# Reordered weight-folding prologue with its own PSUM banks and split weight-load semaphores, and a separate first-image schedule for the V projection and next-image statistics

A Trainium2 kernel in raw Bass, reviewed for correctness before it was run.

## The reference

~~~python
import numpy as np
import jax
import jax.numpy as jnp
def _softmax(x, axis=-1):
    return jax.nn.softmax(x, axis=axis)
def _gelu(x):
    return jax.nn.gelu(x, approximate=True)
def _silu(x):
    return jax.nn.silu(x)
def _sigmoid(x):
    return jax.nn.sigmoid(x)
def _layernorm(x, axis=-1, eps=1e-5):
    m = jnp.mean(x, axis=axis, keepdims=True)
    v = jnp.var(x, axis=axis, keepdims=True)
    return (x - m) / jnp.sqrt(v + eps)
def _scatter_add(tgt, idx, src, axis=0):
    return tgt.at[idx].add(src)
def _segment_sum(src, seg, n):
    return jax.ops.segment_sum(src, seg, n)
kernel_name = 'mk_conv_preact_d1_conv_nhwc256_868303'
def setup_inputs(seed: int = 0):
    np.random.seed(seed)
    _w = jnp.asarray
    def _rec_inputs():
        import jax
        import jax.numpy as jnp
        _gk = jax.random.key(seed)
        x = 7.22e-05 + 1 * jax.random.normal(jax.random.fold_in(_gk, 1), (32, 32, 32, 256), jnp.float32)
        return x
    x = _rec_inputs()
    def _L0_conv_setup():
        import jax, jax.numpy as jnp
        import numpy as np
        C = 256
        key = jax.random.key(seed)
        ks = jax.random.split(key, 9)
        B, H, W = (32, 32, 32)
        s = C ** (-0.5)
        inputs = jax.random.normal(ks[0], (B, H, W, C), jnp.float32)
        Wq = jax.random.normal(ks[1], (C, C), jnp.float32) * s
        Wk = jax.random.normal(ks[2], (C, C), jnp.float32) * s
        Wv = jax.random.normal(ks[3], (C, C), jnp.float32) * s
        Wo = jax.random.normal(ks[4], (C, C), jnp.float32) * s
        bq = jnp.zeros((C,), jnp.float32)
        bk = jnp.zeros((C,), jnp.float32)
        bv = jnp.zeros((C,), jnp.float32)
        bo = jnp.zeros((C,), jnp.float32)
        return {'inputs': inputs, 'Wq': Wq, 'bq': bq, 'Wk': Wk, 'bk': bk, 'Wv': Wv, 'bv': bv, 'Wo': Wo, 'bo': bo}
    _L0_conv_all = _L0_conv_setup()
    _L0_conv_in = {k: v for k, v in _L0_conv_all.items() if k in ('Wq', 'bq', 'Wk', 'bk', 'Wv', 'bv', 'Wo', 'bo', )}
    del _L0_conv_all
    return {
        "x": x,
        "L0_conv_Wq": _L0_conv_in["Wq"],
        "L0_conv_bq": _L0_conv_in["bq"],
        "L0_conv_Wk": _L0_conv_in["Wk"],
        "L0_conv_bk": _L0_conv_in["bk"],
        "L0_conv_Wv": _L0_conv_in["Wv"],
        "L0_conv_bv": _L0_conv_in["bv"],
        "L0_conv_Wo": _L0_conv_in["Wo"],
        "L0_conv_bo": _L0_conv_in["bo"],
    }
def reference(x, L0_conv_Wq, L0_conv_bq, L0_conv_Wk, L0_conv_bk, L0_conv_Wv, L0_conv_bv, L0_conv_Wo, L0_conv_bo):
    import jax
    import jax.numpy as jnp
    def _L0_conv_ref(inputs, Wq, bq, Wk, bk, Wv, bv, Wo, bo):
        import jax, jax.numpy as jnp
        import numpy as np
        C = 256
        B, H, W, c = inputs.shape
        scale = jnp.float32(c) ** (-0.5)
        x = inputs.reshape(B, H * W, c)
        q = x @ Wq + bq
        k = x @ Wk + bk
        v = x @ Wv + bv
        scores = jnp.einsum('bnc,bmc->bnm', q, k) * scale
        attn = jax.nn.softmax(scores, axis=-1)
        attended = jnp.einsum('bnm,bmc->bnc', attn, v)
        out = attended @ Wo + bo
        return out.reshape(B, H, W, c)
    def _gn(v, G=32, eps=1e-5):
        B_, H_, W_, C_ = v.shape
        g = v.reshape(B_, H_, W_, G, C_ // G)
        m = jnp.mean(g, axis=(1, 2, 4), keepdims=True)
        s = jnp.var(g, axis=(1, 2, 4), keepdims=True)
        return ((g - m) / jnp.sqrt(s + eps)).reshape(v.shape)
    def _ln_c(v, eps=1e-6):
        m = jnp.mean(v, axis=-1, keepdims=True)
        s = jnp.var(v, axis=-1, keepdims=True)
        return (v - m) / jnp.sqrt(s + eps)
    def _ln_t(v, eps=1e-5):
        m = jnp.mean(v, axis=-1, keepdims=True)
        s = jnp.var(v, axis=-1, keepdims=True)
        return (v - m) / jnp.sqrt(s + eps)
    def _to_tokens(v):
        B_, H_, W_, C_ = v.shape
        return v.reshape(B_, H_ * W_, C_)
    def _from_tokens(t, like):
        return t.reshape(like.shape)
    x = x + _L0_conv_ref(_gn(x), L0_conv_Wq, L0_conv_bq, L0_conv_Wk, L0_conv_bk, L0_conv_Wv, L0_conv_bv, L0_conv_Wo, L0_conv_bo)
    return x
_drawn_inputs = setup_inputs
def setup_inputs(seed=0):
    import zlib
    import numpy as np
    out = dict(_drawn_inputs(seed))
    spreads = {'L0_conv_bq': (0.0, 0.8),
     'L0_conv_bk': (0.0, 0.8),
     'L0_conv_bv': (0.0, 0.1),
     'L0_conv_bo': (0.0, 0.1)}
    factors = {}
    for name, (base, spread) in spreads.items():
        noise = np.random.default_rng([zlib.crc32(name.encode()), seed]).standard_normal(out[name].shape)
        drawn = base * np.exp(spread * noise) if base else spread * noise
        out[name] = jnp.asarray(drawn.astype(out[name].dtype))
    for name, factor in factors.items():
        out[name] = (out[name] * factor).astype(out[name].dtype)
    return out
~~~

## The kernel before

This version passed the check below.

~~~python
from contextlib import ExitStack
import concourse.bass as bass
from concourse import mybir
F32 = mybir.dt.float32
F32R = mybir.dt.float32r
ALU = mybir.AluOpType
ACT = mybir.ActivationFunctionType
AX_X = mybir.AxisListType.X
P = 128
GROUPS = 32
EPS = 1e-5
def attention_kernel(nc, x, x_turned, wq, bq, wk, bk, wv, bv, wo, bo, out):
    B, H, W, C = x.shape
    N = H * W
    T = N // P
    K = C // P
    CH = 2
    Q = N // CH
    TQ = Q // P
    GC = C // GROUPS
    PIECE = 2
    NP = T // PIECE
    SQ = 32
    NQ = P // SQ
    QB = Q // SQ
    SB = 4
    VC = C + 2
    SCALE = float(C) ** -0.5
    x_v = x.rearrange("b h w c -> b (h w) c").rearrange("b (p t) c -> b p t c", t=T)
    out_v = out.rearrange("b h w c -> b (h w) c").rearrange("b (p t) c -> b p t c", t=T)
    with ExitStack() as ctx:
        def sb(name, shape, dt=F32):
            return ctx.enter_context(nc.sbuf_tensor(name, shape, dt))
        def sem(name):
            return ctx.enter_context(nc.semaphore(name))
        def banks(name, n):
            return [ctx.enter_context(nc.psum_tensor(f"{name}{i}", [P, 512], F32)) for i in range(n)]
        ps_s = banks("ps_s", SB)
        ps_o = banks("ps_o", TQ)
        ps_g = [ps_o[0], ps_o[1], ps_s[2], ps_s[3]]
        ps_stat = [ps_o[2], ps_o[3]]
        ps_w = [ps_o[0], ps_o[1]]
        ident = sb("ident", [P, P])
        group_mean = sb("group_mean", [P, P])
        ones = sb("ones", [P, P])
        minus_half = sb("minus_half", [P, K])
        a_hi = sb("a_hi", [P, K, C], F32R)
        a_lo = sb("a_lo", [P, K, C], F32R)
        vo_hi = sb("vo_hi", [P, K, C], F32R)
        vo_lo = sb("vo_lo", [P, K, C], F32R)
        g_bias = sb("g_bias", [P, K])
        out_bias = sb("out_bias", [P, C])
        x_res = sb("x_res", [P, T, C])
        x_t = sb("x_t", [P, K, N])
        h_hi = sb("h_hi", [P, K, N], F32R)
        h_lo = sb("h_lo", [P, K, N], F32R)
        g_hi = sb("g_hi", [P, K, N], F32R)
        g_lo = sb("g_lo", [P, K, N], F32R)
        v_hi = sb("v_hi", [P, T, VC], F32R)
        v_lo = sb("v_lo", [P, T, C], F32R)
        bn_parts = sb("bn_parts", [P, K, 2, 6])
        chan = sb("chan", [P, K, 2])
        g_mean = sb("g_mean", [P, K])
        dev = sb("dev", [P, K])
        dev2 = sb("dev2", [P, K])
        spread = sb("spread", [P, K])
        g_var = sb("g_var", [P, K])
        rstd = sb("rstd", [P, K])
        s_buf = [sb(f"s_buf{c}", [P, T, Q]) for c in range(CH)]
        p_hi = [sb(f"p_hi{c}", [P, T, Q], F32R) for c in range(CH)]
        p_lo = [sb(f"p_lo{c}", [P, T, Q], F32R) for c in range(CH)]
        top2 = sb("top2", [P, 2, Q])
        top_turned = sb("top_turned", [P, Q])
        part_max = sb("part_max", [P, QB])
        parts = sb("parts", [SQ, NQ, QB])
        query_max = sb("query_max", [P, QB])
        row_max = sb("row_max", [P, Q])
        rden = sb("rden", [P, T])
        o_buf = [sb(f"o_buf{c}", [P, TQ, C]) for c in range(CH)]
        raw = s_buf[1][:, 0:4, :].rearrange("p w (k n) -> p w k n", k=K)
        turned = s_buf[1][:, 4:7, :].rearrange("p w (k n) -> p w k n", k=K)
        tail = s_buf[1][:, 7, :]
        bq_col, bv_col = tail[:, 0:K], tail[:, K:2 * K]
        bo_row = tail[0:1, 8:8 + C]
        bv_wide = o_buf[1][:, 0, 0:K * P].rearrange("p (k n) -> p k n", k=K)
        w_in = sem("w_in")
        const_step = sem("const_step")
        w_turned_ps = sem("w_turned_ps")
        w_turned = sem("w_turned")
        bv_ready = sem("bv_ready")
        fold_ps = sem("fold_ps")
        fold_hi = sem("fold_hi")
        fold_done = sem("fold_done")
        x_landed = [sem(f"x_landed{c}") for c in range(CH)]
        xt_landed = [sem(f"xt_landed{k}") for k in range(K)]
        xres_ready = sem("xres_ready")
        bn_done = sem("bn_done")
        chan_done = sem("chan_done")
        mean_ps = sem("mean_ps")
        small_step = sem("small_step")
        spread_done = sem("spread_done")
        var_ps = sem("var_ps")
        var_done = sem("var_done")
        rstd_done = sem("rstd_done")
        h_done = sem("h_done")
        h_hi_done = sem("h_hi_done")
        h_lo_done = sem("h_lo_done")
        g_ps = sem("g_ps")
        g_hi_done = sem("g_hi_done")
        g_lo_done = sem("g_lo_done")
        v_ps = sem("v_ps")
        v_hi_done = sem("v_hi_done")
        v_lo_done = sem("v_lo_done")
        s_ps = sem("s_ps")
        s_out = sem("s_out")
        top_step = sem("top_step")
        top_turned_done = sem("top_turned_done")
        part_max_done = sem("part_max_done")
        parts_gathered = sem("parts_gathered")
        query_max_done = sem("query_max_done")
        row_max_done = sem("row_max_done")
        diff_done = sem("diff_done")
        p_hi_done = sem("p_hi_done")
        p_done = sem("p_done")
        p_lo_done = sem("p_lo_done")
        o_ps = sem("o_ps")
        rden_done = sem("rden_done")
        o_out = sem("o_out")
        stored = [sem(f"stored{c}") for c in range(CH)]
        block = ctx.enter_context(nc.Block())
        def after(eng, semaphore, value):
            if not isinstance(value, int) or value > 0:
                eng.wait_ge(semaphore, value)
        def images(eng, body):
            body(0, True, False)
            with eng.Fori(1, B - 1) as b:
                body(b, False, False)
            body(B - 1, False, True)
        @block.sync
        def _(sp):
            def load_turned(b):
                after(sp, h_lo_done, b * 2)
                for k in range(K):
                    sp.dma_start(x_t[:, k, :], x_turned[b, k * P:(k + 1) * P, :]).then_inc(xt_landed[k], 16)
            def load_rows(b, c):
                sp.dma_start(x_res[:, c * TQ:(c + 1) * TQ, :],
                             x_v[b, :, c * TQ:(c + 1) * TQ, :]).then_inc(x_landed[c], 16)
            def rows_final(b, c):
                after(sp, o_out, b * 8 + (4 * c + 4))
            def store(b, c):
                sp.dma_start(out_v[b, :, c * TQ:(c + 1) * TQ, :], o_buf[c][:]).then_inc(stored[c], 16)
            load_turned(0)
            for n, w in enumerate((wq, wk, wv, wo)):
                sp.dma_start(raw[:, n, :, :], w.rearrange("(k p) n -> p k n", p=P)).then_inc(w_in, 16)
            with nc.allow_non_contiguous_dma(reason="two short vectors, once"):
                sp.dma_start(bq_col, bq.rearrange("(k p) -> p k", p=P)).then_inc(w_in, 16)
                sp.dma_start(bv_col, bv.rearrange("(k p) -> p k", p=P)).then_inc(w_in, 16)
            sp.dma_start(bo_row, bo.rearrange("(a n) -> a n", a=1)).then_inc(w_in, 16)
            load_rows(0, 0)
            def body(b, first, last):
                if not last:
                    load_turned(b + 1)
                if not first:
                    rows_final(b - 1, 1)
                load_rows(b, 1)
                if not first:
                    store(b - 1, 1)
                rows_final(b, 0)
                if not last:
                    load_rows(b + 1, 0)
                store(b, 0)
            images(sp, body)
            rows_final(B - 1, 1)
            store(B - 1, 1)
            after(sp, stored[0], 16 * B)
            after(sp, stored[1], 16 * B)
        @block.gpsimd
        def _(pool):
            pool.memset(ident[:], 0.0).then_inc(const_step, 1)
            pool.memset(group_mean[:], 1.0 / GC).then_inc(const_step, 1)
            pool.memset(ones[:], 1.0).then_inc(const_step, 1)
            pool.memset(minus_half[:], -0.5).then_inc(const_step, 1)
            pool.memset(v_hi[:, :, C:C + 1].bitcast(F32), 1.0).then_inc(const_step, 1)
            pool.memset(v_hi[:, :, C + 1:VC].bitcast(F32), 0.0).then_inc(const_step, 1)
            pool.wait_ge(const_step, 6)
            pool.affine_select(out=ident[:], in_=ident[:], compare_op=ALU.not_equal, fill=1.0, base=0,
                               pattern=[[-1, P]], channel_multiplier=1).then_inc(const_step, 1)
            blocks = group_mean[:].rearrange("p (g c) -> p g c", c=GC)
            pool.affine_select(out=blocks, in_=blocks, compare_op=ALU.is_ge, fill=0.0, base=0,
                               pattern=[[-GC, P // GC], [0, GC]], channel_multiplier=1).then_inc(const_step, 1)
            pool.wait_ge(const_step, 8)
            pool.affine_select(out=blocks, in_=blocks, compare_op=ALU.is_ge, fill=0.0, base=GC - 1,
                               pattern=[[GC, P // GC], [0, GC]], channel_multiplier=-1).then_inc(const_step, 1)
            def residual(b, c):
                after(pool, x_landed[c], b * 16 + 16)
                rows = x_res[:, c * TQ:(c + 1) * TQ, :]
                pool.tensor_tensor(rows, rows, out_bias[:].unsqueeze(1).broadcast_to([P, TQ, C]),
                                   ALU.add).then_inc(xres_ready, 1)
            def inverse_std(b):
                pool.wait_ge(var_done, b + 1)
                pool.tensor_tensor(rstd[:], g_var[:], minus_half[:], ALU.pow).then_inc(rstd_done, 1)
            inverse_std(0)
            pool.wait_ge(fold_done, 4)
            residual(0, 0)
            def body(b, first, last):
                residual(b, 1)
                if not last:
                    inverse_std(b + 1)
                    residual(b + 1, 0)
            images(pool, body)
        @block.scalar
        def _(act):
            def h_parts(b):
                after(act, s_ps, b * 16)
                for k in range(K):
                    act.wait_ge(h_done, b * 2 + (k + 1))
                    nc.scalar.activation(h_hi[:, k, :], x_t[:, k, :], ACT.Copy).then_inc(h_hi_done, 1)
            def g_part(b, i):
                act.wait_ge(g_ps, b * 4 + (i + 1))
                c, k = i // 2, i % 2
                nc.scalar.activation(g_hi[:, k, c * Q:(c + 1) * Q], ps_g[i][:], ACT.Identity,
                                     bias=g_bias[:, k:k + 1]).then_inc(g_hi_done, 1)
            def v_part(b, i):
                act.wait_ge(v_ps, b * 4 + (i + 1))
                nc.scalar.activation(v_hi[:, 2 * i:2 * i + 2, 0:C], ps_g[i][:].rearrange("p (t n) -> p t n", t=2),
                                     ACT.Copy).then_inc(v_hi_done, 1)
            def scores_out(b, c, m):
                after(act, p_lo_done, b * 8 + (4 * c + m // PIECE + 1 - 8))
                act.wait_ge(s_ps, b * 16 + (8 * c + m + 1))
                nc.scalar.activation(s_buf[c][:, m, :], ps_s[(8 * c + m) % SB][:], ACT.Copy).then_inc(s_out, 1)
            def exponentials_hi(b, c, i):
                rows = slice(i * PIECE, (i + 1) * PIECE)
                if i == 0:
                    after(act, o_ps, b * 8 + (4 * c + 4 - 8))
                act.wait_ge(diff_done, b * 8 + (4 * c + i + 1))
                nc.scalar.activation(p_hi[c][:, rows, :], s_buf[c][:, rows, :], ACT.Exp,
                                     scale=SCALE).then_inc(p_hi_done, 1)
            def exponentials(b, c, i):
                piece = s_buf[c][:, i * PIECE:(i + 1) * PIECE, :]
                nc.scalar.activation(piece, piece, ACT.Exp, scale=SCALE).then_inc(p_done, 1)
            h_parts(0)
            act.wait_ge(fold_ps, 1)
            nc.scalar.activation(a_hi[:], ps_w[0][:].rearrange("p (k n) -> p k n", k=K), ACT.Copy).then_inc(fold_hi, 1)
            act.wait_ge(fold_ps, 2)
            nc.scalar.activation(vo_hi[:], ps_w[1][:].rearrange("p (k n) -> p k n", k=K), ACT.Copy).then_inc(fold_hi, 1)
            act.wait_ge(fold_done, 3)
            for i in range(4):
                g_part(0, i)
            def softmax_beside(b, c, project):
                for i in range(NP - 1):
                    exponentials_hi(b, c, i)
                    if i == 1:
                        project(2)
                    exponentials(b, c, i)
                    if i == 0:
                        project(0)
                        project(1)
                    elif i == 1:
                        project(3)
            def last_exponentials(b, c):
                exponentials_hi(b, c, NP - 1)
                exponentials(b, c, NP - 1)
            def body(b, first, last):
                scores_out(b, 0, 0)
                if not first:
                    last_exponentials(b - 1, 1)
                for m in range(1, T):
                    scores_out(b, 0, m)
                softmax_beside(b, 0, lambda i: v_part(b, i))
                scores_out(b, 1, 0)
                last_exponentials(b, 0)
                for m in range(1, T):
                    scores_out(b, 1, m)
                if not last:
                    h_parts(b + 1)
                softmax_beside(b, 1, (lambda i: None) if last else (lambda i: g_part(b + 1, i)))
            images(act, body)
            last_exponentials(B - 1, 1)
        @block.vector
        def _(dve):
            def channel_stats(b):
                for i in range(4):
                    h, k = i // 2, i % 2
                    if h == 0:
                        dve.wait_ge(xt_landed[k], b * 16 + 16)
                    nc.vector.bn_stats(bn_parts[:, k, h, :], x_t[:, k, h * Q:(h + 1) * Q]).then_inc(bn_done, 1)
            def channel_sums(b):
                for k in range(K):
                    nc.vector.bn_aggr(chan[:, k, :], bn_parts[:, k, :, :]).then_inc(chan_done, 1)
            def group_spread(b):
                dve.wait_ge(mean_ps, b + 1)
                nc.vector.tensor_copy(g_mean[:], ps_stat[0][:, 0:K]).then_inc(small_step, 1)
                dve.wait_ge(small_step, b * 3 + 1)
                nc.vector.tensor_tensor(dev[:], chan[:, :, 0], g_mean[:], ALU.subtract).then_inc(small_step, 1)
                dve.wait_ge(small_step, b * 3 + 2)
                nc.vector.tensor_tensor(dev2[:], dev[:], dev[:], ALU.mult).then_inc(small_step, 1)
                dve.wait_ge(small_step, b * 3 + 3)
                nc.vector.tensor_tensor(spread[:], chan[:, :, 1], dev2[:], ALU.add).then_inc(spread_done, 1)
            def group_variance(b):
                dve.wait_ge(var_ps, b + 1)
                nc.vector.tensor_scalar(g_var[:], ps_stat[1][:, 0:K], EPS, None, ALU.add).then_inc(var_done, 1)
            def normalise(b):
                dve.wait_ge(rstd_done, b + 1)
                for k in range(K):
                    nc.vector.tensor_scalar(x_t[:, k, :], x_t[:, k, :], g_mean[:, k:k + 1], rstd[:, k:k + 1],
                                            ALU.subtract, ALU.mult).then_inc(h_done, 1)
            def h_rest(b, k):
                dve.wait_ge(h_hi_done, b * 2 + (k + 1))
                nc.vector.tensor_tensor(h_lo[:, k, :], x_t[:, k, :], h_hi[:, k, :].bitcast(F32),
                                        ALU.subtract).then_inc(h_lo_done, 1)
            def g_rest(b, i):
                c, k = i // 2, i % 2
                cols = slice(c * Q, (c + 1) * Q)
                dve.wait_ge(g_hi_done, b * 4 + (i + 1))
                nc.vector.scalar_tensor_tensor(out=g_lo[:, k, cols], in0=ps_g[i][:], scalar=g_bias[:, k:k + 1],
                                               in1=g_hi[:, k, cols].bitcast(F32), op0=ALU.add,
                                               op1=ALU.subtract).then_inc(g_lo_done, 1)
            def v_rest(b, i):
                dve.wait_ge(v_hi_done, b * 4 + (i + 1))
                nc.vector.tensor_tensor(v_lo[:, 2 * i:2 * i + 2, :], ps_g[i][:].rearrange("p (t n) -> p t n", t=2),
                                        v_hi[:, 2 * i:2 * i + 2, 0:C].bitcast(F32), ALU.subtract).then_inc(v_lo_done, 1)
            def maxima(b, c, step):
                s, top = s_buf[c], top2[:, 0, :]
                left, right, to, tiles = ((s[:, 0:2, :], s[:, 2:4, :], top2[:], 4),
                                          (top2[:], s[:, 4:6, :], top2[:], 6),
                                          (top, top2[:, 1, :], top, 6),
                                          (top, s[:, 6, :], top, 7),
                                          (top, s[:, 7, :], top, 8))[step]
                if step:
                    dve.wait_ge(top_step, b * 10 + (5 * c + step))
                dve.wait_ge(s_out, b * 16 + (8 * c + tiles))
                nc.vector.tensor_tensor(to, left, right, ALU.max).then_inc(top_step, 1)
            def part_maxima(b, c):
                dve.wait_ge(top_step, b * 10 + (5 * c + 5))
                nc.vector.transpose(top_turned[:], top2[:, 0, :]).then_inc(top_turned_done, 1)
                dve.wait_ge(top_turned_done, b * 2 + (c + 1))
                nc.vector.tensor_reduce(part_max[:], top_turned[:].rearrange("p (i k) -> p i k", k=SQ), AX_X,
                                        ALU.max).then_inc(part_max_done, 1)
            def query_maxima(b, c):
                dve.wait_ge(part_max_done, b * 2 + (c + 1))
                for a in range(NQ):
                    nc.vector.tensor_copy(parts[:, a, :], part_max[a * SQ:(a + 1) * SQ, :]).then_inc(parts_gathered, 1)
                dve.wait_ge(parts_gathered, (b * 2 + (c + 1)) * NQ)
                for a in range(NQ):
                    nc.vector.tensor_reduce(query_max[a * SQ:(a + 1) * SQ, :], parts[:].rearrange("p a i -> p i a"),
                                            AX_X, ALU.max).then_inc(query_max_done, 1)
            def row_maxima(b, c):
                dve.wait_ge(query_max_done, (b * 2 + (c + 1)) * NQ)
                nc.vector.transpose(row_max[:].rearrange("p (i k) -> p i k", k=SQ),
                                    query_max[:].unsqueeze(2).broadcast_to([P, QB, SQ])).then_inc(row_max_done, 1)
            def difference(b, c, i):
                piece = s_buf[c][:, i * PIECE:(i + 1) * PIECE, :]
                if i == 0:
                    dve.wait_ge(row_max_done, b * 2 + (c + 1))
                nc.vector.tensor_tensor(piece, piece, row_max[:].unsqueeze(1).broadcast_to([P, PIECE, Q]),
                                        ALU.subtract).then_inc(diff_done, 1)
            def p_rest(b, c, i):
                rows = slice(i * PIECE, (i + 1) * PIECE)
                if i == 0:
                    after(dve, o_ps, b * 8 + (4 * c + 4 - 8))
                dve.wait_ge(p_done, b * 8 + (4 * c + i + 1))
                nc.vector.tensor_tensor(p_lo[c][:, rows, :], s_buf[c][:, rows, :], p_hi[c][:, rows, :].bitcast(F32),
                                        ALU.subtract).then_inc(p_lo_done, 1)
            def finish(b, c, j):
                t = c * TQ + j
                dve.wait_ge(o_ps, b * 8 + (4 * c + j + 1))
                nc.vector.reciprocal(rden[:, t:t + 1], ps_o[j][:, C:C + 1]).then_inc(rden_done, 1)
                if j == 0:
                    dve.wait_ge(xres_ready, b * 2 + (c + 1))
                    after(dve, stored[c], b * 16)
                dve.wait_ge(rden_done, b * 8 + (4 * c + j + 1))
                nc.vector.scalar_tensor_tensor(out=o_buf[c][:, j, :], in0=ps_o[j][:, 0:C], scalar=rden[:, t:t + 1],
                                               in1=x_res[:, t, :], op0=ALU.mult, op1=ALU.add).then_inc(o_out, 1)
            channel_stats(0)
            dve.wait_ge(bn_done, 4)
            channel_sums(0)
            for n in range(3):
                dve.wait_ge(w_turned_ps, n + 1)
                nc.vector.tensor_copy(turned[:, n, :, :],
                                      ps_w[n % 2][:].rearrange("p (k n) -> p k n", k=K)).then_inc(w_turned, 1)
            group_spread(0)
            dve.wait_ge(w_in, 16 * 7)
            dve.wait_ge(const_step, 9)
            for j in range(K):
                nc.vector.tensor_scalar(bv_wide[:, j, :], ones[:], bv_col[:, j:j + 1], None, ALU.mult).then_inc(bv_ready, 1)
            group_variance(0)
            normalise(0)
            for k in range(K):
                h_rest(0, k)
            for n, (hi, lo) in enumerate(((a_hi, a_lo), (vo_hi, vo_lo))):
                dve.wait_ge(fold_hi, n + 1)
                nc.vector.tensor_tensor(lo[:], ps_w[n][:].rearrange("p (k n) -> p k n", k=K),
                                        hi[:].bitcast(F32), ALU.subtract).then_inc(fold_done, 1)
            dve.wait_ge(fold_ps, 3)
            nc.vector.tensor_copy(g_bias[:], ps_w[0][:, 0:K]).then_inc(fold_done, 1)
            dve.wait_ge(fold_ps, 4)
            nc.vector.tensor_copy(out_bias[:], ps_w[1][:, 0:C]).then_inc(fold_done, 1)
            for i in range(4):
                g_rest(0, i)
            def softmax_beside(b, c, finish_tile, h_next, project, next_stats, next_sums):
                part_maxima(b, c)
                finish_tile(0)
                query_maxima(b, c)
                finish_tile(1)
                row_maxima(b, c)
                h_next(0)
                h_next(1)
                difference(b, c, 0)
                difference(b, c, 1)
                finish_tile(2)
                difference(b, c, 2)
                next_stats()
                project(0)
                next_sums()
                finish_tile(3)
                project(1)
                p_rest(b, c, 0)
                project(2)
                difference(b, c, 3)
                project(3)
                p_rest(b, c, 1)
                p_rest(b, c, 2)
                p_rest(b, c, 3)
            def body(b, first, last):
                def next_stats():
                    if not last:
                        channel_stats(b + 1)
                        dve.wait_ge(bn_done, b * 4 + 8)
                for step in range(5):
                    maxima(b, 0, step)
                softmax_beside(b, 0, (lambda j: None) if first else (lambda j: finish(b - 1, 1, j)),
                               lambda k: None, lambda i: v_rest(b, i),
                               next_stats, (lambda: None) if last else (lambda: channel_sums(b + 1)))
                if not last:
                    group_spread(b + 1)
                maxima(b, 1, 0)
                maxima(b, 1, 1)
                if not last:
                    group_variance(b + 1)
                maxima(b, 1, 2)
                if not last:
                    normalise(b + 1)
                maxima(b, 1, 3)
                maxima(b, 1, 4)
                softmax_beside(b, 1, lambda j: finish(b, 0, j), (lambda k: None) if last else (lambda k: h_rest(b + 1, k)),
                               (lambda i: None) if last else (lambda i: g_rest(b + 1, i)), lambda: None, lambda: None)
            images(dve, body)
            for j in range(TQ):
                finish(B - 1, 1, j)
        @block.tensor
        def _(pe):
            def product(ps, pairs, sem_done, start=True, stop=True):
                for n, (stationary, moving) in enumerate(pairs):
                    last = nc.tensor.matmul(ps, stationary, moving, start=start and n == 0,
                                            stop=stop and n == len(pairs) - 1)
                if sem_done is not None:
                    last.then_inc(sem_done, 1)
            pe.wait_ge(w_in, 16 * 7)
            pe.wait_ge(const_step, 9)
            for n in range(3):
                if n >= 2:
                    pe.wait_ge(w_turned, n - 1)
                for j in range(K):
                    for k in range(K):
                        last = nc.tensor.transpose(ps_w[n % 2][:, j * C + k * P:j * C + (k + 1) * P],
                                                   raw[:, n, k, j * P:(j + 1) * P], ident[:])
                last.then_inc(w_turned_ps, 1)
            wq_t, wk_t, wv_t = (turned[:, n, :, :] for n in range(3))
            wo_sb = raw[:, 3, :, :]
            def fold(n, left_t, right):
                for k in range(K):
                    product(ps_w[n][:, k * C:(k + 1) * C],
                            [(left_t[:, j, k * P:(k + 1) * P], right[:, j, :]) for j in range(K)],
                            fold_ps if k == K - 1 else None)
            def mean_of_groups(b):
                pe.wait_ge(chan_done, b * 2 + 2)
                after(pe, o_out, b * 8 - 8)
                product(ps_stat[0][:, 0:K], [(group_mean[:], chan[:, :, 0])], mean_ps)
            def variance_of_groups(b):
                pe.wait_ge(spread_done, b + 1)
                after(pe, o_out, b * 8 - 8)
                product(ps_stat[1][:, 0:K], [(group_mean[:], spread[:])], var_ps)
            def project_g(b):
                pe.wait_ge(h_hi_done, b * 2 + 2)
                pe.wait_ge(h_lo_done, b * 2 + 2)
                for i in range(4):
                    c, k = i // 2, i % 2
                    if i < 2:
                        after(pe, o_out, b * 8 + (i + 1 - 8))
                    elif i == 2:
                        after(pe, s_out, b * 16)
                    rows, cols = slice(k * P, (k + 1) * P), slice(c * Q, (c + 1) * Q)
                    product(ps_g[i][:], [(a[:, kk, rows], h[:, kk, cols]) for kk in range(K)
                                             for a, h in ((a_hi, h_hi), (a_hi, h_lo), (a_lo, h_hi))], g_ps)
            def project_v(b):
                for i in range(4):
                    if i < 2:
                        after(pe, o_out, b * 8 + (i + 1 - 4))
                    elif i == 2:
                        pe.wait_ge(s_out, b * 16 + 8)
                    for tt in range(2):
                        cols = slice((2 * i + tt) * P, (2 * i + tt + 1) * P)
                        product(ps_g[i][:, tt * C:(tt + 1) * C],
                                [(h[:, kk, cols], w[:, kk, :]) for kk in range(K)
                                 for h, w in ((h_hi, vo_hi), (h_hi, vo_lo), (h_lo, vo_hi))],
                                v_ps if tt == 1 else None)
            def scores(b, c, m):
                if m == 0:
                    pe.wait_ge(g_lo_done, b * 4 + (2 * c + 2))
                if m in (2, 3):
                    pe.wait_ge(v_lo_done if c else g_lo_done, b * 4 + (m + 1))
                after(pe, s_out, b * 16 + (8 * c + m + 1 - SB))
                rows, cols = slice(m * P, (m + 1) * P), slice(c * Q, (c + 1) * Q)
                product(ps_s[(8 * c + m) % SB][:], [(h[:, kk, rows], g[:, kk, cols]) for kk in range(K)
                                                    for h, g in ((h_hi, g_hi), (h_hi, g_lo), (h_lo, g_hi))], s_ps)
            def attend(b, c, j, last_image=False):
                if j == 0:
                    pe.wait_ge(v_lo_done, b * 4 + 4)
                if j >= 2:
                    after(pe, o_out, b * 8 + (4 * c + j + 1 - 4))
                    if c == 0 and not last_image:
                        pe.wait_ge((spread_done, var_done)[j - 2], b + 2)
                ps, cols = ps_o[j], slice(j * P, (j + 1) * P)
                for m in range(T):
                    if j == 0 and m % PIECE == 0:
                        pe.wait_ge(p_lo_done, b * 8 + (4 * c + m // PIECE + 1))
                    nc.tensor.matmul(ps[:, 0:VC], p_hi[c][:, m, cols], v_hi[:, m, :], start=m == 0, stop=False)
                    nc.tensor.matmul(ps[:, 0:C], p_hi[c][:, m, cols], v_lo[:, m, :], start=False, stop=False)
                    last = nc.tensor.matmul(ps[:, 0:VC], p_lo[c][:, m, cols], v_hi[:, m, :], start=False,
                                            stop=m == T - 1)
                last.then_inc(o_ps, 1)
            mean_of_groups(0)
            pe.wait_ge(w_turned, 3)
            fold(0, wq_t, wk_t)
            variance_of_groups(0)
            fold(1, wv_t, wo_sb)
            pe.wait_ge(fold_done, 1)
            for k in range(K):
                product(ps_w[0][:, k:k + 1], [(wk_t[:, j, k * P:(k + 1) * P], bq_col[:, j:j + 1]) for j in range(K)],
                        fold_ps if k == K - 1 else None)
            pe.wait_ge(fold_done, 2)
            pe.wait_ge(bv_ready, K)
            product(ps_w[1][:, 0:C], [(bv_wide[:, j, :], wo_sb[:, j, :]) for j in range(K)]
                    + [(ones[0:1, :], bo_row)], fold_ps)
            pe.wait_ge(fold_done, 4)
            project_g(0)
            def body(b, first, last):
                for m in range(T):
                    scores(b, 0, m)
                if not first:
                    for j in range(TQ):
                        attend(b - 1, 1, j)
                project_v(b)
                for m in range(T):
                    scores(b, 1, m)
                    if m == 1 and not last:
                        mean_of_groups(b + 1)
                    if m == 5 and not last:
                        variance_of_groups(b + 1)
                for j in range(TQ):
                    attend(b, 0, j, last)
                if not last:
                    project_g(b + 1)
            images(pe, body)
            for j in range(TQ):
                attend(B - 1, 1, j)
_INS = ['x'] + [f'L0_conv_{n}' for n in ('Wq', 'bq', 'Wk', 'bk', 'Wv', 'bv', 'Wo', 'bo')]
_OUTS = [((32, 32, 32, 256), 'float32')]
def kernel(**inputs):
    import numpy as _np
    import concourse.bacc as _bacc
    from concourse import mybir as _mybir
    from concourse.bass_utils import run_bass_kernel_spmd as _run
    nc = _bacc.Bacc("TRN2", target_bir_lowering=False, num_devices=1)
    arrays, args = {}, []
    for name in _INS:
        a = _np.ascontiguousarray(inputs[name])
        arrays[f"in_{name}_dram"] = a
        args.append(nc.dram_tensor(f"in_{name}_dram", a.shape, _mybir.dt.from_np(a.dtype), kind="ExternalInput").ap())
    for i, (shape, dtype) in enumerate(_OUTS):
        dt = _mybir.dt.from_np(_np.dtype(dtype))
        args.append(nc.dram_tensor(f"out_{i}_dram", shape, dt, kind="ExternalOutput").ap())
    B, H, W, C = arrays["in_x_dram"].shape
    x_turned = arrays["in_x_dram"].reshape(B, P, H * W // P, C).transpose(0, 3, 2, 1).reshape(B, C, H * W)
    arrays["in_x_turned_dram"] = _np.ascontiguousarray(x_turned)
    turned = nc.dram_tensor("in_x_turned_dram", x_turned.shape, _mybir.dt.float32, kind="ExternalInput").ap()
    attention_kernel(nc, args[0], turned, *args[1:])
    r = _run(nc, [arrays], core_ids=[0])
    got = tuple(r.results[0][f"out_{i}_dram"] for i in range(len(_OUTS)))
    return got[0]
~~~

## The change

The change shortens the start of the kernel. Wq, Wk and bq are loaded first under their own semaphore. Each transposed or folded weight product gets its own PSUM bank, so the query-key fold, the group statistics and the value-output fold can overlap and the first g projection can start sooner. In the first image, which has no previous image to finish, the vector and scalar engines split V and take the next image's statistics before the softmax instead of between its pieces. The steady-state loop and the last image keep their order.

~~~diff
--- before.py
+++ after.py
@@ -38,9 +38,10 @@
         ps_s = banks("ps_s", SB)
         ps_o = banks("ps_o", TQ)
         ps_g = [ps_o[0], ps_o[1], ps_s[2], ps_s[3]]
         ps_stat = [ps_o[2], ps_o[3]]
-        ps_w = [ps_o[0], ps_o[1]]
+        ps_turn = [ps_o[0], ps_o[1], ps_s[2]]
+        ps_a, ps_vo, ps_gb, ps_ob = ps_s[0], ps_s[1], ps_s[3], ps_stat[1]
         ident = sb("ident", [P, P])
         group_mean = sb("group_mean", [P, P])
         ones = sb("ones", [P, P])
         minus_half = sb("minus_half", [P, K])
@@ -82,9 +83,10 @@
         tail = s_buf[1][:, 7, :]
         bq_col, bv_col = tail[:, 0:K], tail[:, K:2 * K]
         bo_row = tail[0:1, 8:8 + C]
         bv_wide = o_buf[1][:, 0, 0:K * P].rearrange("p (k n) -> p k n", k=K)
-        w_in = sem("w_in")
+        wqk_in = sem("wqk_in")
+        wvo_in = sem("wvo_in")
         const_step = sem("const_step")
         w_turned_ps = sem("w_turned_ps")
         w_turned = sem("w_turned")
         bv_ready = sem("bv_ready")
@@ -130,8 +132,10 @@
         block = ctx.enter_context(nc.Block())
         def after(eng, semaphore, value):
             if not isinstance(value, int) or value > 0:
                 eng.wait_ge(semaphore, value)
+        def nothing(*_):
+            pass
         def images(eng, body):
             body(0, True, False)
             with eng.Fori(1, B - 1) as b:
                 body(b, False, False)
@@ -148,15 +152,20 @@
             def rows_final(b, c):
                 after(sp, o_out, b * 8 + (4 * c + 4))
             def store(b, c):
                 sp.dma_start(out_v[b, :, c * TQ:(c + 1) * TQ, :], o_buf[c][:]).then_inc(stored[c], 16)
+            def load_weight(n, w, landed):
+                sp.dma_start(raw[:, n, :, :], w.rearrange("(k p) n -> p k n", p=P)).then_inc(landed, 16)
+            load_weight(0, wq, wqk_in)
+            load_weight(1, wk, wqk_in)
+            with nc.allow_non_contiguous_dma(reason="a short vector, once"):
+                sp.dma_start(bq_col, bq.rearrange("(k p) -> p k", p=P)).then_inc(wqk_in, 16)
             load_turned(0)
-            for n, w in enumerate((wq, wk, wv, wo)):
-                sp.dma_start(raw[:, n, :, :], w.rearrange("(k p) n -> p k n", p=P)).then_inc(w_in, 16)
-            with nc.allow_non_contiguous_dma(reason="two short vectors, once"):
-                sp.dma_start(bq_col, bq.rearrange("(k p) -> p k", p=P)).then_inc(w_in, 16)
-                sp.dma_start(bv_col, bv.rearrange("(k p) -> p k", p=P)).then_inc(w_in, 16)
-            sp.dma_start(bo_row, bo.rearrange("(a n) -> a n", a=1)).then_inc(w_in, 16)
+            load_weight(2, wv, wvo_in)
+            load_weight(3, wo, wvo_in)
+            with nc.allow_non_contiguous_dma(reason="a short vector, once"):
+                sp.dma_start(bv_col, bv.rearrange("(k p) -> p k", p=P)).then_inc(wvo_in, 16)
+            sp.dma_start(bo_row, bo.rearrange("(a n) -> a n", a=1)).then_inc(wvo_in, 16)
             load_rows(0, 0)
             def body(b, first, last):
                 if not last:
                     load_turned(b + 1)
@@ -237,14 +246,14 @@
                                      scale=SCALE).then_inc(p_hi_done, 1)
             def exponentials(b, c, i):
                 piece = s_buf[c][:, i * PIECE:(i + 1) * PIECE, :]
                 nc.scalar.activation(piece, piece, ACT.Exp, scale=SCALE).then_inc(p_done, 1)
+            act.wait_ge(fold_ps, 1)
+            nc.scalar.activation(a_hi[:], ps_a[:].rearrange("p (k n) -> p k n", k=K), ACT.Copy).then_inc(fold_hi, 1)
             h_parts(0)
-            act.wait_ge(fold_ps, 1)
-            nc.scalar.activation(a_hi[:], ps_w[0][:].rearrange("p (k n) -> p k n", k=K), ACT.Copy).then_inc(fold_hi, 1)
-            act.wait_ge(fold_ps, 2)
-            nc.scalar.activation(vo_hi[:], ps_w[1][:].rearrange("p (k n) -> p k n", k=K), ACT.Copy).then_inc(fold_hi, 1)
-            act.wait_ge(fold_done, 3)
+            act.wait_ge(fold_ps, 3)
+            nc.scalar.activation(vo_hi[:], ps_vo[:].rearrange("p (k n) -> p k n", k=K), ACT.Copy).then_inc(fold_hi, 1)
+            act.wait_ge(fold_done, 2)
             for i in range(4):
                 g_part(0, i)
             def softmax_beside(b, c, project):
                 for i in range(NP - 1):
@@ -265,16 +274,19 @@
                 if not first:
                     last_exponentials(b - 1, 1)
                 for m in range(1, T):
                     scores_out(b, 0, m)
-                softmax_beside(b, 0, lambda i: v_part(b, i))
+                if first:
+                    for i in range(4):
+                        v_part(b, i)
+                softmax_beside(b, 0, nothing if first else (lambda i: v_part(b, i)))
                 scores_out(b, 1, 0)
                 last_exponentials(b, 0)
                 for m in range(1, T):
                     scores_out(b, 1, m)
                 if not last:
                     h_parts(b + 1)
-                softmax_beside(b, 1, (lambda i: None) if last else (lambda i: g_part(b + 1, i)))
+                softmax_beside(b, 1, nothing if last else (lambda i: g_part(b + 1, i)))
             images(act, body)
             last_exponentials(B - 1, 1)
         @block.vector
         def _(dve):
@@ -370,32 +382,37 @@
                     after(dve, stored[c], b * 16)
                 dve.wait_ge(rden_done, b * 8 + (4 * c + j + 1))
                 nc.vector.scalar_tensor_tensor(out=o_buf[c][:, j, :], in0=ps_o[j][:, 0:C], scalar=rden[:, t:t + 1],
                                                in1=x_res[:, t, :], op0=ALU.mult, op1=ALU.add).then_inc(o_out, 1)
+            def turned_out(n):
+                dve.wait_ge(w_turned_ps, n + 1)
+                nc.vector.tensor_copy(turned[:, n, :, :],
+                                      ps_turn[n][:].rearrange("p (k n) -> p k n", k=K)).then_inc(w_turned, 1)
+            def fold_rest(n, hi, lo, ps):
+                dve.wait_ge(fold_hi, n + 1)
+                nc.vector.tensor_tensor(lo[:], ps[:].rearrange("p (k n) -> p k n", k=K),
+                                        hi[:].bitcast(F32), ALU.subtract).then_inc(fold_done, 1)
+            turned_out(0)
+            turned_out(1)
             channel_stats(0)
             dve.wait_ge(bn_done, 4)
             channel_sums(0)
-            for n in range(3):
-                dve.wait_ge(w_turned_ps, n + 1)
-                nc.vector.tensor_copy(turned[:, n, :, :],
-                                      ps_w[n % 2][:].rearrange("p (k n) -> p k n", k=K)).then_inc(w_turned, 1)
+            fold_rest(0, a_hi, a_lo, ps_a)
+            dve.wait_ge(fold_ps, 2)
+            nc.vector.tensor_copy(g_bias[:], ps_gb[:, 0:K]).then_inc(fold_done, 1)
             group_spread(0)
-            dve.wait_ge(w_in, 16 * 7)
+            turned_out(2)
+            group_variance(0)
+            dve.wait_ge(wvo_in, 16 * 4)
             dve.wait_ge(const_step, 9)
             for j in range(K):
                 nc.vector.tensor_scalar(bv_wide[:, j, :], ones[:], bv_col[:, j:j + 1], None, ALU.mult).then_inc(bv_ready, 1)
-            group_variance(0)
             normalise(0)
             for k in range(K):
                 h_rest(0, k)
-            for n, (hi, lo) in enumerate(((a_hi, a_lo), (vo_hi, vo_lo))):
-                dve.wait_ge(fold_hi, n + 1)
-                nc.vector.tensor_tensor(lo[:], ps_w[n][:].rearrange("p (k n) -> p k n", k=K),
-                                        hi[:].bitcast(F32), ALU.subtract).then_inc(fold_done, 1)
-            dve.wait_ge(fold_ps, 3)
-            nc.vector.tensor_copy(g_bias[:], ps_w[0][:, 0:K]).then_inc(fold_done, 1)
+            fold_rest(1, vo_hi, vo_lo, ps_vo)
             dve.wait_ge(fold_ps, 4)
-            nc.vector.tensor_copy(out_bias[:], ps_w[1][:, 0:C]).then_inc(fold_done, 1)
+            nc.vector.tensor_copy(out_bias[:], ps_ob[:, 0:C]).then_inc(fold_done, 1)
             for i in range(4):
                 g_rest(0, i)
             def softmax_beside(b, c, finish_tile, h_next, project, next_stats, next_sums):
                 part_maxima(b, c)
@@ -422,16 +439,24 @@
                 p_rest(b, c, 2)
                 p_rest(b, c, 3)
             def body(b, first, last):
                 def next_stats():
-                    if not last:
-                        channel_stats(b + 1)
-                        dve.wait_ge(bn_done, b * 4 + 8)
+                    channel_stats(b + 1)
+                    dve.wait_ge(bn_done, b * 4 + 8)
                 for step in range(5):
                     maxima(b, 0, step)
-                softmax_beside(b, 0, (lambda j: None) if first else (lambda j: finish(b - 1, 1, j)),
-                               lambda k: None, lambda i: v_rest(b, i),
-                               next_stats, (lambda: None) if last else (lambda: channel_sums(b + 1)))
+                if first:
+                    next_stats()
+                    for i in range(4):
+                        v_rest(b, i)
+                    channel_sums(b + 1)
+                    softmax_beside(b, 0, nothing, nothing, nothing, nothing, nothing)
+                elif last:
+                    softmax_beside(b, 0, lambda j: finish(b - 1, 1, j), nothing, lambda i: v_rest(b, i),
+                                   nothing, nothing)
+                else:
+                    softmax_beside(b, 0, lambda j: finish(b - 1, 1, j), nothing, lambda i: v_rest(b, i),
+                                   next_stats, lambda: channel_sums(b + 1))
                 if not last:
                     group_spread(b + 1)
                 maxima(b, 1, 0)
                 maxima(b, 1, 1)
@@ -441,10 +466,10 @@
                 if not last:
                     normalise(b + 1)
                 maxima(b, 1, 3)
                 maxima(b, 1, 4)
-                softmax_beside(b, 1, lambda j: finish(b, 0, j), (lambda k: None) if last else (lambda k: h_rest(b + 1, k)),
-                               (lambda i: None) if last else (lambda i: g_rest(b + 1, i)), lambda: None, lambda: None)
+                softmax_beside(b, 1, lambda j: finish(b, 0, j), nothing if last else (lambda k: h_rest(b + 1, k)),
+                               nothing if last else (lambda i: g_rest(b + 1, i)), nothing, nothing)
             images(dve, body)
             for j in range(TQ):
                 finish(B - 1, 1, j)
         @block.tensor
@@ -454,23 +479,19 @@
                     last = nc.tensor.matmul(ps, stationary, moving, start=start and n == 0,
                                             stop=stop and n == len(pairs) - 1)
                 if sem_done is not None:
                     last.then_inc(sem_done, 1)
-            pe.wait_ge(w_in, 16 * 7)
-            pe.wait_ge(const_step, 9)
-            for n in range(3):
-                if n >= 2:
-                    pe.wait_ge(w_turned, n - 1)
+            wq_t, wk_t, wv_t = (turned[:, n, :, :] for n in range(3))
+            wo_sb = raw[:, 3, :, :]
+            def turn_weight(n):
                 for j in range(K):
                     for k in range(K):
-                        last = nc.tensor.transpose(ps_w[n % 2][:, j * C + k * P:j * C + (k + 1) * P],
+                        last = nc.tensor.transpose(ps_turn[n][:, j * C + k * P:j * C + (k + 1) * P],
                                                    raw[:, n, k, j * P:(j + 1) * P], ident[:])
                 last.then_inc(w_turned_ps, 1)
-            wq_t, wk_t, wv_t = (turned[:, n, :, :] for n in range(3))
-            wo_sb = raw[:, 3, :, :]
-            def fold(n, left_t, right):
+            def fold(ps, left_t, right):
                 for k in range(K):
-                    product(ps_w[n][:, k * C:(k + 1) * C],
+                    product(ps[:, k * C:(k + 1) * C],
                             [(left_t[:, j, k * P:(k + 1) * P], right[:, j, :]) for j in range(K)],
                             fold_ps if k == K - 1 else None)
             def mean_of_groups(b):
                 pe.wait_ge(chan_done, b * 2 + 2)
@@ -528,23 +549,30 @@
                     nc.tensor.matmul(ps[:, 0:C], p_hi[c][:, m, cols], v_lo[:, m, :], start=False, stop=False)
                     last = nc.tensor.matmul(ps[:, 0:VC], p_lo[c][:, m, cols], v_hi[:, m, :], start=False,
                                             stop=m == T - 1)
                 last.then_inc(o_ps, 1)
+            pe.wait_ge(wqk_in, 16 * 3)
+            pe.wait_ge(const_step, 9)
+            turn_weight(0)
+            turn_weight(1)
+            pe.wait_ge(w_turned, 2)
+            fold(ps_a, wq_t, wk_t)
+            for k in range(K):
+                product(ps_gb[:, k:k + 1], [(wk_t[:, j, k * P:(k + 1) * P], bq_col[:, j:j + 1]) for j in range(K)],
+                        fold_ps if k == K - 1 else None)
             mean_of_groups(0)
+            pe.wait_ge(wvo_in, 16 * 4)
+            turn_weight(2)
+            variance_of_groups(0)
             pe.wait_ge(w_turned, 3)
-            fold(0, wq_t, wk_t)
-            variance_of_groups(0)
-            fold(1, wv_t, wo_sb)
-            pe.wait_ge(fold_done, 1)
-            for k in range(K):
-                product(ps_w[0][:, k:k + 1], [(wk_t[:, j, k * P:(k + 1) * P], bq_col[:, j:j + 1]) for j in range(K)],
-                        fold_ps if k == K - 1 else None)
+            fold(ps_vo, wv_t, wo_sb)
+            pe.wait_ge(bv_ready, K)
+            pe.wait_ge(var_done, 1)
+            product(ps_ob[:, 0:C], [(bv_wide[:, j, :], wo_sb[:, j, :]) for j in range(K)]
+                    + [(ones[0:1, :], bo_row)], fold_ps)
             pe.wait_ge(fold_done, 2)
-            pe.wait_ge(bv_ready, K)
-            product(ps_w[1][:, 0:C], [(bv_wide[:, j, :], wo_sb[:, j, :]) for j in range(K)]
-                    + [(ones[0:1, :], bo_row)], fold_ps)
+            project_g(0)
             pe.wait_ge(fold_done, 4)
-            project_g(0)
             def body(b, first, last):
                 for m in range(T):
                     scores(b, 0, m)
                 if not first:
@@ -552,9 +580,9 @@
                         attend(b - 1, 1, j)
                 project_v(b)
                 for m in range(T):
                     scores(b, 1, m)
-                    if m == 1 and not last:
+                    if m == (3 if first else 1) and not last:
                         mean_of_groups(b + 1)
                     if m == 5 and not last:
                         variance_of_groups(b + 1)
                 for j in range(TQ):
~~~

## The check

The check is the build for the chip, then a run in the instruction-level simulator with its race detector on. The run must end, and the outputs must be finite and agree with the reference within bounds. The ways it can end:

A. it passes
B. a data race: two accesses to the same memory (SBUF, PSUM or DRAM) that nothing orders, a PSUM bank conflict among them
C. a semaphore race: a wait that different increments can meet, or an increment or clear that is not ordered with a wait and can change what the wait sees
D. deadlock or hang: instructions wait on each other for ever, whether the build finds the cycle, the simulator stops, or the run times out
E. NaN or inf turns up in an output or on the way
F. wrong values: finite, but they differ from the reference by more than the check allows
G. a read of memory that was never written or still holds another tile's data, or an access out of bounds
H. the build refuses the kernel: no space, an operand or instruction that the hardware rules do not allow, or a check of the builder such as low-precision accumulation
I. the chip stops the program with an error

## The review, before the run

**PSUM banks in the prologue (riskiest).** The map is `ps_turn` = o0, o1, s2; `ps_a` = s0; `ps_vo` = s1; `ps_gb` = s3; `ps_stat` = o2, o3; `ps_ob` = o3.
- o0, o1: transposes, then copies by `turned_out(0)` and `turned_out(1)`. PE passes `pe.wait_ge(w_turned, 2)` long before `project_g(0)` rewrites them.
- s2: `turn_weight(2)`, read by `turned_out(2)`. PE waits `w_turned` 3 before `project_g` tile 2.
- s3: `ps_gb`, read by the `g_bias` copy, which is the second `fold_done`. `pe.wait_ge(fold_done, 2)` precedes `project_g` tile 3.
- s0: read by ACT (`fold_hi` 1), then by DVE after its `fold_hi` wait (`fold_done` 1).
- s1: ACT reads after `fold_ps` 3, and DVE reads after `fold_hi` 2 (`fold_done` 3). `scores(0,0,1)` rewrites s1 after `pe.wait_ge(fold_done, 4)`.
- o3: the variance result is read by `group_variance(0)`. PE waits `var_done` 1 before `ps_ob`. The `out_bias` copy is `fold_done` 4, which PE awaits before `body(0)` and so before `variance_of_groups(1)`.

No two engines hold one bank unordered.

**Renumbered counts.**
- `fold_ps`: a 1, g_bias 2, vo 3, out_bias 4. All come from PE in program order. ACT waits 1 and 3; DVE waits 2 and 4.
- `fold_done`: a_lo 1, g_bias 2, vo_lo 3, out_bias 4. All come from DVE. ACT's wait of 2 covers `g_bias`. PE's 2 covers `a_hi`, `a_lo` and `g_bias`, since DVE had waited on `fold_hi`. Pool's 4 covers `out_bias`. `project_v(0)`, which needs vo_hi and vo_lo, comes after PE's 4.
- `wqk_in`: wq, wk, bq = 48. `wvo_in`: wv, wo, bv, bo = 64. Each wait asks for the full total, so no partial DMA count can satisfy it.

**Deadlock in the prologue.** Order of progress:
- PE turns 0 and 1, DVE copies them, and PE folds a and g_bias. ACT writes `a_hi`. DVE runs statistics, a_lo and g_bias.
- PE computes the mean, DVE the spread. PE turns 2 and computes the variance. DVE runs `turned_out(2)`, `group_variance` and `bv_wide`.
- PE runs the vo fold and ob. Pool's rstd releases `normalise`, then ACT `h_parts` and DVE `h_rest`. ACT writes `vo_hi`, which DVE needs for `fold_rest(1)`.

Moving `a_hi` ahead of `h_parts(0)` is necessary, because DVE needs `fold_hi` 1 before it can reach `normalise`. No wait points forward around a cycle.

**First image.** ACT runs eight `scores_out`, then four `v_part`. PE's `project_v(0)` needs `s_out` 8, already given. DVE finishes its maxima, then `channel_stats(1)`, which needs `xt_landed` 32. SP issues that load after `h_lo_done` 2, from the prologue. `v_rest` follows, giving `v_lo_done` 4 for `scores(0,1,2)` and `scores(0,1,3)`; `channel_sums(1)` gives `chan_done` 4. PE takes the mean after m=3. Its m=4 then waits `s_out` 9, which ACT produces after the softmax pieces. DVE waits `mean_ps` 2 only after `softmax_beside(0,0)`, so the chain closes.

**SBUF reuse.** `raw`, `turned` and `tail` live in `s_buf[1]`, which ACT first rewrites after `s_ps` 9; every PE read of them is earlier in PE order. DVE's `bv_col` read reaches PE through `bv_ready`. `bv_wide` in `o_buf[1]` is rewritten only after `o_ps` 5. `chan` is rewritten after `mean_ps` 1 and the spread. `bn_parts` is re-read after `bn_done` 8.

**Other images.** The middle branch passes the same callbacks in the same places. The last image passes `nothing`, and the unguarded `next_stats` is never called there. `nothing(*_)` accepts zero or one argument. No `ps_w` or `w_in` remains.

**Numerics and build.** The arithmetic, operands and accumulation groups are unchanged, and every PSUM column read was written. There are 48 semaphores, below the 256 on the core, of which some are reserved.

**Least trust:** bank o3, shared by the variance and the output bias in the prologue. `var_done` 1 and `fold_done` 4 close it.

A 92%, B 3%, C 1%, D 2%, E 0.3%, F 1%, G 0.4%, H 0.2%, I 0.1%

Forecast: A

## The result

The version passed the check.

## Why

The run shows only that the version passes. The reasons below come from the code, and every slip named is not run.

**Order on the scalar engine.** DVE's code has `fold_rest(0, a_hi, a_lo, ps_a)`, which waits `fold_hi` 1, ahead of `normalise(0)`. ACT's `h_parts(0)` waits `h_done` 1 and 2, which `normalise(0)` raises. The change therefore puts the `a_hi` copy in front of `h_parts(0)`. With the old ACT order, ACT would stop at `h_done` with the `a_hi` copy behind it. DVE would stop at `fold_hi` 1 with `normalise(0)` behind it. Neither could move.

**Renumbered `fold_ps`.** PE now raises it for a, g_bias, vo and out_bias in that order. ACT waits `act.wait_ge(fold_ps, 3)` before it reads `ps_vo`. Left at the old value 2, that wait would be met by the g_bias product, and ACT could read bank `ps_s[1]` before the vo fold was done.

**Bank `ps_o[3]`.** It holds the first variance and then the output bias. `pe.wait_ge(var_done, 1)` puts DVE's `group_variance(0)` read before the `ps_ob` write. `pe.wait_ge(fold_done, 4)` puts the `out_bias` copy before the next variance. The same wait protects `ps_s[1]` until the subtraction that makes `vo_lo` has read it, and it covers `vo_hi` and `vo_lo` for `project_v(0)`. `bv_ready` and `g_lo_done` come from later DVE instructions in these places. Whether the checker would take them as enough without the explicit waits is not settled.

**Early `project_g(0)`.** `pe.wait_ge(fold_done, 2)` covers `a_lo` and the `g_bias` copy. It covers `a_hi` too, since DVE waited `fold_hi` 1 first. Banks `ps_o[0]` and `ps_o[1]` were freed by `w_turned` 2, `ps_s[2]` by `w_turned` 3, and `ps_s[3]` by the `g_bias` copy.

**Split load semaphores.** `wqk_in` is awaited at 48 after three loads and `wvo_in` at 64 after four. Each wait is the full total. A lower threshold on the old shared `w_in` could have been met by a mixture of loads.

**The first-image schedule.** DVE takes all four `v_rest` before the softmax only under `if first:`. There, `project_v(0)` has no positive `o_out` wait. In image 1 its first tile waits `o_out` 8+1-4 = 5, which `finish(0, 1, 0)` raises inside `softmax_beside`. If that image used the first-image order, `v_rest(1, 0)` would stand before that finish in DVE's code. DVE would wait on ACT's `v_hi_done`, ACT on `v_ps`, PE on `o_out`, and the finish would stand behind DVE's own wait.

**Next-image statistics.** `channel_stats(1)` waits `xt_landed` 32, and SP loads that image after `h_lo_done` 2. `channel_sums(1)` follows `mean_ps` 1 and the first spread, so `chan` is free. `scores(0, 1, 0)` to `scores(0, 1, 3)` use no data of image 1, but trips 2 and 3 wait `v_lo_done` 3 and 4, which stand behind `channel_stats(1)` in DVE's code and so behind that load. The mean's place after trip 3 looks like a choice for speed: at trip 1 its wait would also be satisfied.

Nothing shown says how much time the new order saves.

## On a chip

The Trainium skill's page "PSUM — Partial Sum Buffer" says that two engines on one bank and quadrant at once raise an error on the chip and mostly corrupt data. The orderings against that here are semaphore waits in the code, which the simulator's detector accepted. No chip run is shown, so the timing and the float32r arithmetic on hardware remain open.

## The review in hindsight

The forecast was right. The deciding step was the bank map with a releasing wait or count for each bank with a new tenant, together with the renumbered `fold_ps` and `fold_done` counts. The deadlock walk also found the constraint that matters most: "Moving `a_hi` ahead of `h_parts(0)` is necessary".

Two places were thinner than the rest. For `bn_parts` the review closed only the re-read through `bn_done` 8. The overwrite of `bn_parts` by `channel_stats(1)` against the earlier `bn_aggr` read also needed a line. It is closed by `mean_ps` 1, which PE raises only after `chan_done` 2.

The review also showed that the first-image order is free of deadlock. It did not say why that order must stay out of the loop, which the `o_out` wait in `project_v` shows.

## What to carry to other kernels

When a prologue is reordered, rebuild the count of every shared semaphore from the new program order, then check what each old threshold now means. For each PSUM bank that gets a new tenant, name the last reader and the wait that releases it. When work is moved earlier for the first trip only, check which waits vanish on that trip, because the same order may close a cycle on later trips. Give loads that are needed at different times their own semaphores and wait for the full total of each.
